# A change to a kernel

A Trainium2 kernel in raw Bass. Each change is traced through the code before it is run; then its result is given, and at the end why.

## The inputs

From the reference program:

~~~python
kernel_name = 'mk_xattn_ffn_d1_seqx_r2_e8bc42'
~~~

The reference program's inputs, by name, type and shape:

~~~text
x: float32 [4, 1024, 512]
ctx_1024: float32 [4, 1024, 512]
mask_BxS2_bf1: bool [4, 1024]
L0_ffn_wqkv: float32 [2, 512, 1536]
L0_ffn_q_scale: float32 [2, 64]
L0_ffn_k_scale: float32 [2, 64]
L0_ffn_wo: float32 [2, 512, 512]
L0_ffn_ln_g: float32 [2, 512]
L0_ffn_ln_b: float32 [2, 512]
L0_ffn_w1: float32 [2, 512, 2730]
L0_ffn_b1: float32 [2, 2730]
L0_ffn_w2: float32 [2, 1365, 512]
L0_ffn_b2: float32 [2, 512]
~~~

## The kernel

This version passes the check below. Parts that the changes do not touch are left out, as marked.

~~~python
import itertools
import numpy as np
import concourse.bass as bass
from concourse import mybir
from concourse.alu_op_type import AluOpType as ALU
F32 = mybir.dt.float32
F32R = mybir.dt.float32r
U8 = mybir.dt.uint8
ACT = mybir.ActivationFunctionType
AX = mybir.AxisListType.X
P = 128
BATCH, SEQ, DIM = 4, 1024, 512
TPB = SEQ // P
TILES = BATCH * TPB
HALF = DIM // 2
KC = DIM // P
HEADS, HD = 8, 64
# ... lines 18 to 20 left out
HC = (HID + P - 1) // P
# ... lines 22 to 24 left out
GROUP = 4
GROUPS = TILES // GROUP
QK_SCALE = 8.0
EPS = 1e-5
NORM_FLOOR = 1e-12
# ... lines 30 to 57 left out
        self.engine, self.passed = engine, {}
    def wait_ge(self, sem, value):
        if value > self.passed.get(id(sem), 0):
            self.passed[id(sem)] = value
            self.engine.wait_ge(sem, value)
# ... lines 63 to 89 left out
def lap(n, ring, by=16):
    return by * (n // ring + 1)
# ... lines 92 to 99 left out
def early_tile(s):
    i, odd = divmod(s - NORMALISE_AT, 2)
    return i if 0 <= i < GROUP and not odd else None
def split_pieces(j):
    return (10, 11) if j == FULL else (j,)
def build(nc, x, ctx, mask, wqkv, q_scale, k_scale, wo, ln_g, ln_b, w1, b1, w2, b2, consts, out):
    S = Sems(nc)
    fixed = Plan(nc, FREE_BASE)
    ident = fixed.tensor("ident", [P, P])
    half_power = fixed.tensor("half_power", [P, 16])
    stats = fixed.tensor("stats", [P, 2, 32])
    small = fixed.tensor("small", [P, 4, 32])
    norm = fixed.tensor("norm", [P, 2, 32])
# ... lines 113 to 144 left out
    B.total = plan.ring("ctx_total", 1, [P, 2, DIM], F32R)
# ... lines 146 to 159 left out
    B.key_put = plan.tensor("key_put", [1, SEQ], F32R)
# ... lines 161 to 169 left out
    attends, ffns = [], []
    for l in range(DEPTH):
        A, sfx = Mem(), f"_{l}"
        plan = Plan(nc, at_late)
        A.kT = plan.tensor("kT" + sfx, [P, 2, PAIRS, SEQ], F32R)
        A.v_rows = plan.tensor("v_rows" + sfx, [P, TPB, HEADS * HD])
        A.qT = plan.ring("qT", 2, [P, 2, DIM], F32R, sfx)
        A.far = plan.tensor("far" + sfx, [P, WIN])
        A.prob = plan.ring("lprob", PAIRS, [P, 2, WIN], F32, sfx)
        A.probT = plan.ring("lprobT", 2, [P, 2, WIN], F32, sfx)
        A.oT = plan.tensor("oT" + sfx, [P, 2, DIM], F32R)
        assert plan.at <= at_gain
        plan = Plan(nc, at_early)
        A.rope_cos = plan.tensor("rope_cos" + sfx, [P, TPB, 2 * HD])
        A.rope_sin = plan.tensor("rope_sin" + sfx, [P, TPB, 2 * HD])
        A.scales = plan.tensor("scales" + sfx, [P, 2 * HD])
        A.h_in = plan.ring("s_in", 2, [P, DIM], F32, sfx)
        A.hT = plan.ring("hT", 2, [P, 2, DIM], F32R, sfx)
        assert plan.at == at_early + ATTEND_FIRST_BYTES <= at_ffn + 2 * BLOCK_BYTES
        A.square = plan.tensor("square" + sfx, [P, 2, DIM])
        A.with_cos = plan.tensor("with_cos" + sfx, [P, 2, DIM])
        A.with_sin = plan.tensor("with_sin" + sfx, [P, 2, DIM])
        A.turned_qk = plan.tensor("turned_qk" + sfx, [P, 2, DIM])
        assert plan.at <= at_out
        plan = Plan(nc, at_out)
        A.res_in = plan.ring("s_res", 2, [P, DIM], F32, sfx)
        A.s_out = plan.ring("a_out", 2, [P, DIM], F32, sfx)
# ... lines 197 to 270 left out
    def rows_bank(l, t):
        return banks[5] if l and t < 2 else banks[1]
    def qk_banks(t):
# ... lines 274 to 279 stand in the diff
        return 2 * d + 1, 2 * d
    def h_in_lap(l, t):
        return 32 * (l * (TILES - GROUP) // 2 + (t - GROUP) // 2 + 1)
# ... lines 283 to 285 left out
    heads16 = lambda s: s.rearrange("p a (h d) -> p (a h) d", d=HD)
    flat = lambda s: s.rearrange("p a n -> p (a n)")
    by_head = lambda s: s.rearrange("p (h d) -> p h d", h=HEADS)
    chunks = lambda s: s.rearrange("p (c n) -> p c n", c=KC)
    lower, upper = slice(0, HD), slice(HD, P)
    half_of = (lower, upper)
    def sync_program(e):
# ... lines 293 to 295 left out
        def load_attend_weights(l):
            if l:
                w.wait_ge(S("down"), GROUP * ((l * GROUPS - 1) * HC + 3))
            wq = wqkv[l].rearrange("(c p) n -> p c n", p=P)
            for order, part in enumerate(PARTS):
                cols = slice(part * DIM, (part + 1) * DIM)
                load(wqkv_raw[:, :, cols], wq[:, :, cols], S("wqkv_in", order))
        def load_out_weights(l):
            if l:
                w.wait_ge(S("down"), GROUP * GROUPS * HC * l)
                w.wait_ge(S("u"), GROUPS * HC * l)
            load(wo_raw[:, :, :], wo[l].rearrange("(c p) n -> p c n", p=P), S("wqkv_in", 3))
        def wait_stored(l, feed, t):
            for i in (t, t - 1) if t else (t,):
                n = l * TILES + i
                if feed == "ffn":
                    w.wait_ge(S("a_store", n % 2), lap(n, 2))
                elif l:
                    w.wait_ge(S("f_store", (n - TILES) % GROUP), lap(n - TILES, GROUP))
                else:
                    w.wait_ge(S("s_store", i % 2), lap(i, 2))
# ... lines 317 to 331 left out
        def band():
# ... lines 333 to 335 left out
            for s in range(TILES + 7):
                if s + 1 < TILES:
                    band_load(s + 1)
                if s < TILES and s % TPB == 0:
                    w.wait_ge(S("key_put"), s // TPB)
# ... lines 341 to 371 left out
        def start_attend(l):
            A = attends[l]
            if l:
                w.wait_ge(S("down"), GROUP * ((l * GROUPS - 1) * HC + 5))
# ... lines 376 to 389 left out
        def attend(l):
# ... lines 391 to 399 left out
            if l:
                w.wait_ge(S("down"), GROUP * GROUPS * HC * l)
                w.wait_ge(S("f_out"), base)
                for i in range(GROUP):
                    w.wait_ge(S("f_store", i), lap(base - GROUP + i, GROUP))
# ... lines 405 to 411 left out
            for s in range(TILES + 3):
# ... lines 413 to 418 left out
                if i is not None:
                    w.wait_ge(S("norm_sum"), base + s)
# ... lines 421 to 424 left out
                for p in range(PAIRS):
                    if (s, p) == (TILES - 1, PAIRS - 1):
                        w.wait_ge(S("qk_projected"), base + TILES)
                        w.wait_ge(S("early_store"), 16 * GROUP * (l + 1))
# ... lines 429 to 432 left out
                    if (s, p) == (TILES - 6, 0):
                        if l:
                            w.wait_ge(S("down"), GROUP * GROUPS * HC * l)
                        else:
                            w.wait_ge(S("s_normed"), TILES)
                            for k in (0, 1):
                                w.wait_ge(S("x1_store", k), lap(TILES - 2 + k, 2))
                                w.wait_ge(S("s_store", k), lap(TILES - 2 + k, 2))
# ... lines 441 to 445 left out
                    if (s, p) == (TILES + 1, 0):
                        w.wait_ge(S("k_turned"), base + TILES)
# ... lines 448 to 471 left out
        def ffn(l):
# ... lines 473 to 478 left out
            def load_residual(t):
                n, (b, r) = base + t, rows(t)
                if n >= GROUP:
                    w.wait_ge(S("f_store", n % GROUP), lap(n - GROUP, GROUP))
# ... lines 483 to 495 left out
            for k in (0, 1):
                w.wait_ge(S("a_store", k), lap(base + TILES - 2 + k, 2))
# ... lines 498 to 540 left out
        for i in range(GROUP):
            w.wait_ge(S("f_store", i), lap(DEPTH * TILES - GROUP + i, GROUP))
    def tensor_program(e):
# ... lines 544 to 554 left out
        def band_mix(t):
# ... lines 556 to 565 left out
            total = B.total[t // TPB % 2]
            e.matmul(bank, B.even[t % 2][:, :], total[:, 0, :], start=False, stop=False)
            e.matmul(bank, B.even[t % 2][:, :], total[:, 1, :], start=False, stop=True).then_inc(S("mix"), 1)
# ... lines 569 to 576 left out
        def band_turn_ctx(t):
            w.wait_ge(S("ctx_in", t % 3), lap(t, 3))
            w.wait_ge(S("keyT_low"), t)
            transposes(banks[0], B.ctx_in[t % 3], KC, S("ctx_turned"))
        def band_scores(t):
# ... lines 582 to 585 left out
            w.wait_ge(S("score_max"), t - 1)
            w.wait_ge(S("ones"), 2)
            w.wait_ge(S("key_put"), t // TPB + 1)
# ... lines 589 to 593 left out
        def band_total(t):
# ... lines 595 to 599 left out
            e.matmul(bank_pair[:, 0, :], B.ones[:, :], B.ctx_sum[:, :], start=True, stop=True).then_inc(S("total"), 1)
        def turn_first_rows(l):
            n = l * TILES
            w.wait_ge(S("s_in", n % 2), lap(n, 2, 32))
# ... lines 604 to 608 left out
        def project(l, t, first, last):
            A, base = attends[l], l * TILES
            n = base + t
            for at in range(first, last):
                part, (c, i) = PARTS[at // 12], divmod(at % 12, 3)
                bank = banks[0] if part == 2 else qk_banks(t)[:, part, :]
                if (c, i) == (0, 0):
                    w.wait_ge(S("hT_low"), n + 1)
                    w.wait_ge(S("attend_weight_high"), KC * (4 * l + at // 12 + 1))
                    if part == 2:
                        w.wait_ge(S("v_rows"), n)
                        w.wait_ge(S("a_out"), base + max(0, t - 3))
                        if t == 0:
                            w.wait_ge(S("f_out") if l else S("keyT_low"), base - 3 if l else TILES)
                    elif t > 1:
                        w.wait_ge(S("with_sin"), 2 * n - 1 + part)
                    elif t:
                        w.wait_ge(S("f_out") if l else S("x1") if part else S("total_low"),
                                  base - 2 + part if l else TILES if part else BATCH)
                    elif l:
                        w.wait_ge(S("gate") if part else S("u"), l * GROUPS * HC - 1 + part)
                    else:
                        w.wait_ge(S("score_max"), TILES)
                cols = slice(part * DIM, (part + 1) * DIM)
                ins = e.matmul(bank, A.hT[n % 2][:, i % 2, c * P:(c + 1) * P], (wqkv_l if i == 2 else wqkv_h)[:, c, cols],
                               start=(c, i) == (0, 0), stop=(c, i) == (KC - 1, 2))
                if (c, i) == (KC - 1, 2) and part:
                    ins.then_inc(S("v_projected") if part == 2 else S("qk_projected"), 1)
# ... lines 637 to 655 left out
        def attend(l):
            A, base = attends[l], l * TILES
            def turn_h(t):
                n = base + t
                w.wait_ge(S("s_in", n % 2), lap(n, 2, 32))
# ... lines 661 to 668 left out
            def turn_q(t):
                n = base + t
                w.wait_ge(S("qk_scaled"), 2 * n + 1)
                w.wait_ge(S("hT_low"), base + min(t + 3, TILES))
                if t >= 1:
                    wait_copied(n - 1, 0, 1)
                transposes(banks[1], A.turned_qk[:, 0, :], KC, S("q_turned"))
# ... lines 676 to 684 left out
            def scores(t, d):
# ... lines 686 to 691 left out
                if t == 0 and d == 0:
                    w.wait_ge(S("u") if l else S("score_max"), GROUPS * HC * l if l else TILES)
                    w.wait_ge(S("with_sin"), 2 * n + 2)
# ... lines 695 to 707 left out
            def wait_scaled(n, p, i):
                if p not in LATE_PAIRS:
                    w.wait_ge(S("pscaled"), PAIRS * n + p + 1)
                elif i:
# ... lines 712 to 726 left out
            def mix(t, d):
# ... lines 728 to 733 left out
                for turned, p in enumerate(duo(d)):
                    wait_copied(n, d, turned + 1)
                    for j in range(tiles):
                        for i, half in enumerate(half_of):
                            h = 2 * p + i
                            ins = e.matmul(banks[5][half, p * P:(p + 1) * P],
                                           A.v_rows[:, k - tiles + 1 + j, h * HD:(h + 1) * HD],
# ... lines 741 to 754 left out
            for s in range(TILES + 3):
                t, tail = s - 2, s - 3
                live, ended = 0 <= t < TILES, 0 <= tail < TILES
                inside = 1 < s < TILES
                if s == 0:
# ... lines 760 to 772 stand in the diff
                    if live:
                        scores(t, d)
                    if inside:
                        project(l, s, PROJECTED[d][0], PROJECTED[d][1])
# ... lines 777 to 784 left out
                    if mixing:
                        turn_probabilities(*turned)
                    if (s, d) == (2, 0):
                        turn_h(3)
                    if inside and d == 0:
                        project(l, s, PROJECTED[0][1], PROJECTED[0][2])
# ... lines 791 to 800 left out
                    if d and 2 <= s <= TILES:
                        turn_q(s - 1)
# ... lines 803 to 809 left out
                    if inside and d:
                        project(l, s, PROJECTED[1][1], PROJECTED[1][2])
                    if mixing:
                        mix(*turned)
                    if (s, d) == (TILES + 2, 0):
                        up(l, 0, 1, 0)
        def turn_early(l, t):
            n = l * TILES + t
            w.wait_ge(S("early_again"), 16 * GROUP * (l + 1))
            if t < 2:
                w.wait_ge(S("with_sin"), 2 * (l + 1) * TILES - 1 + t)
# ... lines 821 to 849 left out
        def ffn(l):
            Fm, base, step = ffns[l], l * TILES, l * GROUPS * HC
            def down(g, j):
# ... lines 853 to 856 left out
                for i in range(GROUP):
# ... lines 858 to 874 left out
                    ins.then_inc(S("down"), 1)
# ... lines 876 to 899 left out
    def scalar_program(e):
# ... lines 901 to 903 left out
        def attend_split_begin(l, order):
            _, low, raw = attend_weight((PARTS + ("wo",))[order])
            w.wait_ge(S("wqkv_in", order), 16 * (l + 1))
            copy(low, raw).then_inc(S("attend_weight_round"), KC)
        def attend_split_finish(l, order):
            high, _, raw = attend_weight((PARTS + ("wo",))[order])
            w.wait_ge(S("attend_weight_low"), KC * (4 * l + order + 1))
            copy(high, raw).then_inc(S("attend_weight_high"), KC)
# ... lines 912 to 931 left out
        def band_total(t):
# ... lines 933 to 935 left out
            w.wait_ge(S("total"), b + 1)
            w.wait_ge(S("mix"), TPB * (b - 1))
            copy(B.total[b % 2][:, 0, :], bank_pair[:, 0, :]).then_inc(S("total_high"), 1)
# ... lines 939 to 947 left out
        def band_turn_ctx(t):
# ... lines 949 to 952 left out
            w.wait_ge(S("ctx_in", t % 3), lap(t, 3))
# ... lines 954 to 956 left out
        def band_put_stream(t):
            w.wait_ge(S("x1_offset"), t + 1)
            if t >= 2:
                w.wait_ge(S("s_store", t % 2), lap(t - 2, 2))
            normalise(B.s_out[t % 2][:, :], B.x1_out[t % 2][:, :], B.moments[:, 4 + t % 4, :]).then_inc(S("s_normed"), 1)
        def band_exponentials(t):
            n, sm, p = window(t)[2], B.soft[:, t % 8, :], B.prob[t % 2]
            w.wait_ge(S("score_max"), t + 1)
            w.wait_ge(S("probT_turned"), t - 1)
            e.activation(p[:, 0:n], B.score[:, 0:n], ACT.Exp, bias=sm[:, 0:1], scale=-1.0,
                         accum_out=sm[:, 3:4]).then_inc(S("prob"), 1)
            w.wait_ge(S("mix"), t - 1)
            e.activation(B.even[t % 2][:, :], B.masked_diag[:, :], ACT.Exp, bias=sm[:, 0:1],
# ... lines 970 to 974 left out
        def split_h(l, t):
            A, n = attends[l], l * TILES + t
            w.wait_ge(S("h_turned"), n + 1)
            w.wait_ge(S("qk_projected"), n - 1)
# ... lines 979 to 984 stand in the diff
            w.wait_ge(S("masked_diag"), 1)
            for s in range(TILES + 7):
# ... lines 987 to 991 left out
                if s == TILES + 5:
                    split_h(0, 1)
                if 0 <= s - 4 < TILES:
                    band_split_probabilities(s - 4)
                if s == TILES + 2:
                    split_h(0, 0)
                if 0 <= s - 2 < TILES:
                    band_turn_query(s - 2)
                if 0 <= s - 1 < TILES:
# ... lines 1001 to 1006 stand in the diff
                    band_exponentials(s - 3)
                if 0 <= s - 1 < TILES:
                    band_normalise_query(s - 1)
        def attend(l):
            A, base = attends[l], l * TILES
            def wait_phase():
                if l:
                    w.wait_ge(S("down"), GROUP * GROUPS * HC * l)
                    w.wait_ge(S("f_out"), base)
# ... lines 1016 to 1033 stand in the diff
                prob = A.prob[h // 2][:, h % 2, 0:cols]
                w.wait_ge(S("lmax"), u + 1)
                e.activation(prob, prob, ACT.Exp, bias=sm[:, h:h + 1], scale=-1.0,
# ... lines 1037 to 1042 left out
            def split_k(t):
                n, cols = base + t, slice(t % TPB * P, (t % TPB + 1) * P)
                w.wait_ge(S("k_turned"), n + 1)
# ... lines 1046 to 1069 left out
            for s in range(TILES + 3):
                t, tail = s - 2, s - 3
                live, ended = 0 <= t < TILES, 0 <= tail < TILES
                for d in (0, 1):
# ... lines 1074 to 1081 stand in the diff
                        for h in range(4 * d, 4 * d + 4):
                            probabilities(t, h)
                    if 0 <= turned[0] < TILES:
                        copy_turned(*turned)
                    if (s, d) == (TILES, 1):
                        split_normalised(l, 0, early_bank(0))
# ... lines 1088 to 1095 stand in the diff
                    if (s, d) == (1, 1):
                        keep_v(1)
# ... lines 1098 to 1107 stand in the diff
                            ffn_split_begin(l, j)
                        if (s, d) == finish:
                            ffn_split_finish(l, j)
# ... lines 1111 to 1132 left out
        def split_u(l, g, j):
# ... lines 1134 to 1136 left out
            w.wait_ge(S("down"), GROUP * (q - 2))
            if stacked(g, j):
                copy(turned_u(l, g, j)[0:n, :, :],
                     Fm.u[q % 2][0:n, :].unsqueeze(1).to_broadcast([n, 2, GROUP * P])).then_inc(S("uT_high"), 1)
            else:
                copy(turned_u(l, g, j)[0:n, 0, :], Fm.u[q % 2][0:n, :]).then_inc(S("uT_high"), 1)
        def ffn(l):
            for g in range(GROUPS):
                for j in range(HC):
# ... lines 1146 to 1157 left out
                    if l + 1 < DEPTH and g == GROUPS - 1 and 5 <= j:
                        order, finish = divmod(j - 5, 2)
                        if finish:
                            attend_split_finish(l + 1, order)
                        else:
                            attend_split_begin(l + 1, order)
                    if l + 1 < DEPTH and (g, j) == (GROUPS - 1, 9):
                        split_h(l + 1, 0)
# ... lines 1166 to 1169 left out
    def vector_program(e):
        w = Waits(e)
        settled = itertools.count(1)
        def settle(ins):
            ins.then_inc(S("vector_settled"), 1)
            w.wait_ge(S("vector_settled"), next(settled))
        def low(to, source, high, done):
            e.tensor_tensor(to, source, high.bitcast(F32), ALU.subtract).then_inc(done, 1)
        def attend_split(l, order, quarter=None):
            _, lo, raw = attend_weight((PARTS + ("wo",))[order])
            done = KC * (4 * l + order)
            if quarter is None:
                w.wait_ge(S("attend_weight_round"), done + KC)
                e.tensor_tensor(lo, raw, lo.bitcast(F32), ALU.subtract).then_inc(S("attend_weight_low"), KC)
            else:
                w.wait_ge(S("attend_weight_round"), done + (KC if l else quarter + 1))
                low(lo[:, quarter, :], raw[:, quarter, :], lo[:, quarter, :], S("attend_weight_low"))
        def ffn_split(l, j, third=None):
            for piece in split_pieces(j):
# ... lines 1189 to 1192 left out
                else:
                    cols = slice(third * DIM, (third + 1) * DIM)
                    ins = e.tensor_tensor(lo[:, cols], raw[:, cols], lo[:, cols].bitcast(F32), ALU.subtract)
                    if third == 2:
                        ins.then_inc(S("ffn_weight_low"), 1)
        def band_moments(source, st, name, t):
            settle(e.bn_stats(st[:, 0:6], source))
            e.bn_aggr(st[:, 12:14], st[:, 0:6]).then_inc(S(name + "_moments"), 1)
        def band_query_statistics(t):
            w.wait_ge(S("x_in", t % 7), lap(t, 7))
            band_moments(B.x_in[t % 7][:, :], B.moments[:, t % 4, :], "x", t)
        def band_denominators(t):
# ... lines 1205 to 1207 left out
            settle(e.scalar_tensor_tensor(out=sm[:, 4:5], in0=sm[:, 2:3], scalar=float(SEQ), in1=sm[:, 3:4],
                                          op0=ALU.mult, op1=ALU.add))
            e.reciprocal(sm[:, 5:6], sm[:, 4:5]).then_inc(S("band_rden"), 1)
        def band_total(t):
            if t % TPB < TPB - 1:
                return
            total = B.total[t // TPB % 2]
            w.wait_ge(S("total_high"), t // TPB + 1)
            low(total[:, 1, :], bank_pair[:, 0, :], total[:, 0, :], S("total_low"))
        def band_add_x(t):
# ... lines 1218 to 1220 left out
            if t >= 2:
                w.wait_ge(S("x1_store", t % 2), lap(t - 2, 2))
                w.wait_ge(S("s_normed"), t - 1)
            e.scalar_tensor_tensor(out=x1[:, :], in0=(banks[5], bank_pair[:, 1, :])[t % 2], scalar=sm[:, 5:6],
                                   in1=B.x_in[t % 7][:, :], op0=ALU.mult, op1=ALU.add).then_inc(S("x1"), 1)
# ... lines 1226 to 1239 left out
        def band_exponents(t):
# ... lines 1241 to 1244 left out
            e.tensor_tensor_reduce(B.score[:, 0:n], banks[2 + t % 2][:, 0:n], B.outside[:, off:off + n], -BAND_SCALE, -MASKED,
                                   ALU.add, ALU.min, B.soft[:, t % 8, 0:1]).then_inc(S("score_max"), 1)
        def split_first_rows(l):
            n = l * TILES
# ... lines 1249 to 1260 stand in the diff
                    band_split_probabilities(s - 4)
                if s == TILES + 2:
                    split_first_rows(0)
# ... lines 1264 to 1271 left out
                if 0 <= s - WEIGHTS_AT - 3 < 4 * KC:
                    attend_split(0, *divmod(s - WEIGHTS_AT - 3, KC))
        def attend(l):
            A, base = attends[l], l * TILES
            def split_h(t):
                n = base + t
                h = A.hT[n % 2]
                w.wait_ge(S("hT_high"), n + 1)
                low(h[:, 1, :], rows_bank(l, t), h[:, 0, :], S("hT_low"))
            def divide(t, p):
                n, sm, cols = base + t, small[:, (base + t) % 2, :], reach(t)[2]
# ... lines 1283 to 1287 left out
                if p in LATE_PAIRS:
                    ins = e.tensor_scalar(prob[:, 1, 0:cols], prob[:, 1, 0:cols], inverse[:, 1:2], None, ALU.mult)
                else:
                    ins = e.tensor_tensor(prob[:, :, 0:cols], prob[:, :, 0:cols],
                                          inverse.unsqueeze(2).to_broadcast([P, 2, cols]), ALU.mult)
                ins.then_inc(S("pscaled"), 1)
            def maximum(t, h):
                n, cols, sm = base + t, reach(t)[2], small[:, (base + t) % 2, :]
# ... lines 1296 to 1299 left out
                e.tensor_tensor_reduce(A.prob[h // 2][:, h % 2, 0:cols], quad[:, pair_banks(h // 2) + h % 2, 0:cols],
                                       A.far[:, WIN - cols:], 1.0, BIG, ALU.add, ALU.min, sm[:, h:h + 1]).then_inc(S("lmax"), 1)
# ... lines 1302 to 1304 left out
                w.wait_ge(S("qT_high"), n + 1)
                low(q[:, 1, :], banks[1], q[:, 0, :], S("qT_low"))
            def split_k(t):
# ... lines 1308 to 1325 stand in the diff
                low(A.oT[:, 1, :], banks[5], A.oT[:, 0, :], S("oT_low"))
            def add_residual(t):
                n = base + t
                w.wait_ge(S("wo_done"), n + 1)
                w.wait_ge(S("s_res", n % 2), lap(n, 2))
                if n >= 2:
                    w.wait_ge(S("a_store", n % 2), lap(n - 2, 2))
                e.tensor_tensor(A.s_out[n % 2][:, :], banks[0], A.res_in[n % 2][:, :], ALU.add).then_inc(S("a_out"), 1)
            for s in range(TILES + 3):
                t, tail = s - 2, s - 3
                live, ended = 0 <= t < TILES, 0 <= tail < TILES
                for d in (0, 1):
                    early = early_tile(s) if d else None
                    if d and ended:
                        split_out(tail)
                    if live:
                        for h in range(4 * d, 4 * d + 4):
# ... lines 1343 to 1352 stand in the diff
                        split_normalised(l, 0, early_bank(0))
                        split_normalised(l, 1, early_bank(1))
                    if live:
# ... lines 1356 to 1359 left out
                        for third in range(3):
                            if steps[third] == (s, d):
                                ffn_split(l, j, third)
# ... lines 1363 to 1379 stand in the diff
                        add_residual(tail - 1)
                    if (s, d) == (TILES, 1):
# ... lines 1382 to 1385 left out
        def early_centre(l, t):
            n, square = l * TILES + t, attends[l].square
            st = stats[:, t % 2, :]
            w.wait_ge(S("early_in"), 32 * (l * GROUP + t + 1))
            settle(e.bn_stats(st[:, 0:6], square[:, 0, :]))
# ... lines 1391 to 1393 left out
            settle(e.scalar_tensor_tensor(out=square[:, 1, :], in0=square[:, 0, :], scalar=st[:, 12:13], in1=ffns[l].gain[:, :],
                                          op0=ALU.subtract, op1=ALU.mult))
        def early_scale(l, t):
            h = attends[l].square[:, 1, :]
            w.wait_ge(S("ln_rstd"), l * TILES + t + 1)
            e.scalar_tensor_tensor(out=h, in0=h, scalar=stats[:, t % 2, 15:16], in1=ffns[l].shift[:, :], op0=ALU.mult,
                                   op1=ALU.add).then_inc(S("ln_normed"), 1)
        def moments(l, t):
# ... lines 1402 to 1404 left out
            settle(e.bn_stats(st[:, 0:6], Fm.h_in[n % 2][:, :]))
            e.bn_aggr(st[:, 12:14], st[:, 0:6]).then_inc(S("ln_moments"), 1)
        def normalise(l, t):
# ... lines 1408 to 1412 left out
            settle(e.scalar_tensor_tensor(out=h, in0=Fm.h_in[n % 2][:, :], scalar=st[:, 12:13], in1=Fm.gain[:, :],
                                          op0=ALU.subtract, op1=ALU.mult))
            w.wait_ge(S("ln_rstd"), n + 1)
            e.scalar_tensor_tensor(out=h, in0=h, scalar=st[:, 15:16], in1=Fm.shift[:, :], op0=ALU.mult,
                                   op1=ALU.add).then_inc(S("ln_normed"), 1)
# ... lines 1418 to 1422 left out
        def make_u(l, g, j):
# ... lines 1424 to 1427 left out
            e.scalar_tensor_tensor(out=Fm.u[q % 2][0:n, :], in0=up_bank(2 * (g * HC + j) + 1)[0:n, :],
                                   scalar=Fm.bias1[0:n, 0, j:j + 1], in1=Fm.gate[q % 2][0:n, :], op0=ALU.add,
                                   op1=ALU.mult).then_inc(S("u"), 1)
# ... lines 1431 to 1435 left out
        def ffn(l):
            Fm, base, step = ffns[l], l * TILES, l * GROUPS * HC
            def finish_group(g):
                for i in range(GROUP):
# ... lines 1440 to 1442 left out
                    w.wait_ge(S("down"), GROUP * (step + g * HC + FULL) + i + 1)
                    e.tensor_tensor(res, y_banks[i], res, ALU.add).then_inc(S("f_out"), 1)
            for g in range(GROUPS):
                for j in range(HC):
# ... lines 1447 to 1460 left out
                    if l + 1 < DEPTH and g == GROUPS - 1 and j in (5, 7, 9):
                        attend_split(l + 1, (j - 5) // 2)
# ... lines 1463 to 1469 left out
    def pool_program(e):
        w = Waits(e)
        settled = itertools.count(1)
        def settle(ins):
            ins.then_inc(S("pool_settled"), 1)
            w.wait_ge(S("pool_settled"), next(settled))
        def band_add_to_sum(t):
            w.wait_ge(S("sum_in", t % 2), lap(t, 2))
            if t % TPB == 0:
                w.wait_ge(S("total"), t // TPB)
                ins = e.tensor_scalar(B.ctx_sum[:, :], B.sum_in[t % 2][:, :], 1.0, 0.0, ALU.mult, ALU.add)
            else:
                w.wait_ge(S("ctx_sum"), t)
                ins = e.tensor_tensor(B.ctx_sum[:, :], B.ctx_sum[:, :], B.sum_in[t % 2][:, :], ALU.add)
            ins.then_inc(S("ctx_sum"), 1)
        def reciprocal_deviation(st, name, n):
            w.wait_ge(S(name + "_moments"), n + 1)
            settle(e.tensor_scalar(st[:, 14:15], st[:, 13:14], 1.0, EPS, ALU.mult, ALU.add))
            return e.tensor_tensor(st[:, 15:16], st[:, 14:15], half_power[:, 0:1], ALU.pow)
        def band_offset(t, at, name):
            st = B.moments[:, at + t % 4, :]
            settle(reciprocal_deviation(st, name, t))
            e.tensor_scalar(st[:, 14:15], st[:, 12:13], st[:, 15:16], -1.0, ALU.mult,
                            ALU.mult).then_inc(S(name + "_offset"), 1)
# ... lines 1494 to 1498 left out
        def band_masks(t):
            if t % TPB == 0:
                b = t // TPB
# ... lines 1502 to 1507 stand in the diff
            e.memset(B.ones[:, :], 1.0).then_inc(S("ones"), 1)
            w.wait_ge(S("ident_in"), 16)
            e.tensor_scalar(B.masked_diag[:, :], ident[:, :], -MASKED, 2 * MASKED, ALU.mult, ALU.add).then_inc(S("masked_diag"), 1)
            w.wait_ge(S("ones"), 1)
            e.tensor_scalar(B.one_row[:, :], B.ones[0:1, :], 1.0, 0.0, ALU.mult, ALU.add).then_inc(S("ones"), 1)
            for s in range(TILES + 7):
                if s > 4:
                    for t in sums_at(s):
# ... lines 1516 to 1521 stand in the diff
                    band_ctx_low(s - 1)
                if 0 <= s - 2 < TILES:
                    band_masks(s - 2)
                if s <= 4:
                    for t in sums_at(s):
# ... lines 1527 to 1537 stand in the diff
                    w.wait_ge(S("f_out"), base)
                    w.wait_ge(S("f_store", 0), lap(base - GROUP, GROUP))
                else:
                    w.wait_ge(S("mix"), TILES)
                    w.wait_ge(S("x1"), TILES)
            def divide(t, p):
                n, cols, sm = base + t, reach(t)[2], small[:, (base + t) % 2, :]
# ... lines 1545 to 1556 stand in the diff
                w.wait_ge(S("with_cos"), 2 * n + part + 1)
                w.wait_ge(S("with_sin"), 2 * n + part + 1)
                w.wait_ge(S("k_turned") if part else S("q_turned"), n)
                for a, b in ((0, h2), (h2, 0)):
                    e.tensor_tensor(turned[:, :, a:a + h2], cos[:, :, a:a + h2], sin[:, :, b:b + h2],
                                    ALU.add).then_inc(S("rotated"), 1)
            def scale_rotated(t, part):
# ... lines 1564 to 1586 stand in the diff
                    divide(t, 3)
                if early_tile(s) is not None:
                    inverse_deviation(l, early_tile(s))
        def inverse_deviation(l, t):
            reciprocal_deviation(stats[:, t % 2, :], "ln", l * TILES + t).then_inc(S("ln_rstd"), 1)
        def ffn(l):
            Fm, base = ffns[l], l * TILES
            def residual(t):
# ... lines 1595 to 1598 left out
                else:
                    w.wait_ge(S("res_in", n % GROUP), lap(n, GROUP))
                w.wait_ge(S("bias2_in"), 16 * (l + 1))
                e.tensor_tensor(res, res, Fm.bias2[:, :], ALU.add).then_inc(S("res_bias"), 1)
                if l == DEPTH - 1:
# ... lines 1604 to 1606 left out
                    e.tensor_tensor(res, res, (Fm.x1_last if is_last(l, t) else Fm.x1_in)[:, :], ALU.add).then_inc(S("res_x1"), 1)
# ... lines 1608 to 1623 left out
def shape_constants():
# ... lines 1625 to 1629 left out
    half_idx = np.arange(0, HD, 2, dtype=f)
    inv_freq = f(1.0) / f(10000.0) ** (half_idx / f(HD))
    t = np.arange(SEQ, dtype=f)
    freqs = t[:, None] * inv_freq[None, :]
    base = (half_idx + f(0.4 * HD)) / f(1.4 * HD)
    power = (t - f(SEQ // 2)) / f(128.0)
    scale = base[None, :] ** power[:, None]
    cos, sin = np.cos(freqs), np.sin(freqs)
    c, s = [], []
    for sc, m in ((scale, -QK_SCALE), (f(1.0) / scale, 1.0)):
        c += [cos * sc * f(m), cos * sc * f(m)]
        s += [sin * sc * f(m), -sin * sc * f(m)]
    tile = lambda parts: np.ascontiguousarray(
        np.concatenate(parts, 1).astype(f).reshape(TPB, P, 2 * HD).transpose(1, 0, 2))
    return {"ident": np.eye(P, dtype=f), "zeros": np.zeros((BATCH, DIM), f), "outside": outside, "far": far,
            "rope_cos": tile(c), "rope_sin": tile(s)}
# ... lines 1646 to 1664 left out
~~~

## The check

Each version is built for the chip and then run in the instruction-level simulator with its race detector on. The run must end, and the outputs must be finite and agree with the reference within bounds. A version can fail by a data race, a semaphore race, a deadlock, NaN or inf, wrong values, a read of memory that it has not written, or a refusal by the build. The simulator fills memory that was never written with NaN and refuses most reads of bytes that still belong to an earlier tile.

## Change 1, to the kernel above

~~~diff
--- before.py
+++ after.py
@@ -274,6 +274,8 @@
         return bank_pair if t else quad[:, 2:4, :]
     def rotated_tile(s):
         return 0 if s == 0 else s - 1 if 2 <= s <= TILES else None
+    def rotated_by_gpsimd(l, t, part):
+        return 4 * (l * TILES + t) + 2 * (part + 1) - 2 * (l + ((t, part) > (0, 0)))
     def pair_banks(p):
         return 2 - 2 * (p % 2)
     def duo(d):
@@ -760,13 +762,13 @@
                     turn_h(1)
                     project(l, 0, 0, 12)
                 if s == 1:
-                    project(l, 1, 12, 36)
+                    project(l, 1, 12, 24)
                     turn_h(2)
+                    project(l, 1, 24, 36)
+                    turn_q(0)
                     project(l, 1, 0, 6)
-                    turn_q(0)
-                    project(l, 1, 6, 9)
                     turn_k(0)
-                    project(l, 1, 9, 12)
+                    project(l, 1, 6, 12)
                 for d in (0, 1):
                     turned = (t, 0) if d else (t - 1, 1)
                     mixing = 0 <= turned[0] < TILES
@@ -979,6 +981,20 @@
             if n == 0:
                 w.wait_ge(S("scores"), TILES - 1)
             copy(A.hT[n % 2][:, 0, :], rows_bank(l, t)).then_inc(S("hT_high"), 1)
+        def square(l, t):
+            n = l * TILES + t
+            w.wait_ge(S("qk_projected"), n + 1)
+            w.wait_ge(S("norm_sum"), n)
+            if t == 0 and l:
+                w.wait_ge(S("down"), GROUP * GROUPS * HC * l)
+            elif t == 0:
+                w.wait_ge(S("score_max"), TILES)
+                w.wait_ge(S("total"), BATCH)
+                w.wait_ge(S("key_put"), BATCH)
+            i = early_tile(t)
+            if i is not None:
+                w.wait_ge(S("early_store"), 16 * (l * GROUP + i + 1))
+            e.activation(flat(attends[l].square[:, :, :]), flat(qk_banks(t)), ACT.Square).then_inc(S("squared"), 1)
         def band():
             w.wait_ge(S("half_power"), 1)
             e.activation(small[:, 0, 0:16], half_power[:, :], ACT.Exp).then_inc(S("table"), 1)
@@ -1001,6 +1017,8 @@
                     band_turn_ctx(s - 1)
                 if 0 <= s - 6 < TILES:
                     band_put_stream(s - 6)
+                if s == TILES + 4:
+                    square(0, 0)
                 if 0 <= s + SUM_AHEAD - 1 < TILES:
                     band_total(s + SUM_AHEAD - 1)
                 if 0 <= s - 3 < TILES:
@@ -1016,18 +1034,6 @@
                 else:
                     w.wait_ge(S("mix"), TILES)
                     w.wait_ge(S("x1"), TILES)
-            def square(t):
-                n = base + t
-                w.wait_ge(S("qk_projected"), n + 1)
-                w.wait_ge(S("norm_sum"), n)
-                if t == 0 and l:
-                    w.wait_ge(S("down"), GROUP * GROUPS * HC * l)
-                elif t == 0:
-                    wait_phase()
-                i = early_tile(t)
-                if i is not None:
-                    w.wait_ge(S("early_store"), 16 * (l * GROUP + i + 1))
-                e.activation(flat(A.square[:, :, :]), flat(qk_banks(t)), ACT.Square).then_inc(S("squared"), 1)
             def probabilities(t, h):
                 n, cols, sm = base + t, reach(t)[2], small[:, (base + t) % 2, :]
                 u = 8 * n + h
@@ -1074,8 +1080,8 @@
                     turned = (t, 0) if d else (t - 1, 1)
                     if l and (s, d) == (0, 0):
                         split_h(l, 1)
-                    if d == 0 and rotated_tile(s) is not None:
-                        square(rotated_tile(s))
+                    if d == 0 and rotated_tile(s) is not None and (l or s):
+                        square(l, rotated_tile(s))
                     if d and ended:
                         split_out(tail)
                     if live:
@@ -1088,8 +1094,14 @@
                         split_normalised(l, 1, early_bank(1))
                     if d == 0 and s < TILES and s != 1:
                         keep_v(s)
+                    if l and (s, d) == (0, 0):
+                        e.activation(small[:, 0, 0:16], half_power[:, :], ACT.Exp).then_inc(S("table"), 1)
                     if d == 0 and 1 <= s < TILES - 1:
                         split_h(l, s + 1)
+                    if l and (s, d) == (2, 0):
+                        attend_split_begin(l, 3)
+                    if l and (s, d) == (3, 0):
+                        attend_split_finish(l, 3)
                     if d and 1 <= s <= TILES:
                         split_q(s - 1)
                         split_k(s - 1)
@@ -1098,10 +1110,6 @@
                     if (s, d) == (TILES, 1):
                         split_normalised(l, 2, early_bank(2))
                         split_normalised(l, 3, early_bank(3))
-                    if l and (s, d) == (1, 1):
-                        attend_split_begin(l, 3)
-                    if l and (s, d) == (2, 1):
-                        attend_split_finish(l, 3)
                     for j, begin, finish in ((0, (TILES - 5, 0), (TILES - 2, 0)), (1, (TILES, 1), (TILES + 1, 1)),
                                              (2, (TILES + 1, 0), None)):
                         if (s, d) == begin:
@@ -1249,12 +1257,18 @@
             h = attends[l].hT[n % 2]
             w.wait_ge(S("hT_high"), n + 1)
             low(h[:, 1, :], rows_bank(l, 0), h[:, 0, :], S("hT_low"))
+        def norm_sum(l, t):
+            n = l * TILES + t
+            w.wait_ge(S("squared"), n + 1)
+            e.tensor_reduce(norm[:, n % 2, 0:16], heads16(attends[l].square[:, :, :]), AX, ALU.add).then_inc(S("norm_sum"), 1)
         def band():
             for s in range(TILES + 7):
                 if 0 <= s - 1 < TILES:
                     band_query_statistics(s - 1)
                 if 0 <= s - 4 < TILES:
                     band_denominators(s - 4)
+                if s == TILES + 4:
+                    norm_sum(0, 0)
                 if 0 <= s - 5 < TILES:
                     band_add_x(s - 5)
                 if 0 <= s - 4 < TILES:
@@ -1308,18 +1322,29 @@
                 n, cols = base + t, slice(t % TPB * P, (t % TPB + 1) * P)
                 w.wait_ge(S("kT_high"), n + 1)
                 low(A.kT[:, 1, :, cols], chunks(banks[4]), A.kT[:, 0, :, cols], S("kT_low"))
-            def norm_sum(t):
-                n = base + t
-                w.wait_ge(S("squared"), n + 1)
-                e.tensor_reduce(norm[:, n % 2, 0:16], heads16(A.square[:, :, :]), AX, ALU.add).then_inc(S("norm_sum"), 1)
             def rope(t, part, to, table, name):
                 n = base + t
                 cols = table[:, t % TPB, part * HD:(part + 1) * HD]
                 w.wait_ge(S("rope_scaled"), 2 * (l + 1))
                 w.wait_ge(S("squared"), n + 1)
-                w.wait_ge(S("rotated"), 4 * (n - 1) + 2 * (part + 1))
+                if t or l:
+                    last = (l, t - 1) if t else (l - 1, TILES - 1)
+                    w.wait_ge(S("rotated"), rotated_by_gpsimd(*last, part))
+                if t == 1 and part:
+                    w.wait_ge(S("first_rotated"), 2 * (l + 1))
                 e.tensor_tensor(by_head(to[:, part, :]), by_head(qk_banks(t)[:, part, :]),
                                 cols.unsqueeze(1).to_broadcast([P, HEADS, HD]), ALU.mult).then_inc(S(name), 1)
+            def rotate_first_keys():
+                n, h2 = base, HD // 2
+                turned, cos, sin = (by_head(x[:, 1, :]) for x in (A.turned_qk, A.with_cos, A.with_sin))
+                w.wait_ge(S("with_cos"), 2 * n + 2)
+                w.wait_ge(S("with_sin"), 2 * n + 2)
+                w.wait_ge(S("k_turned"), n)
+                if l:
+                    w.wait_ge(S("f_store", 0), lap(base - GROUP, GROUP))
+                for a, b in ((0, h2), (h2, 0)):
+                    e.tensor_tensor(turned[:, :, a:a + h2], cos[:, :, a:a + h2], sin[:, :, b:b + h2],
+                                    ALU.add).then_inc(S("first_rotated"), 1)
             def split_out(t):
                 n = base + t
                 w.wait_ge(S("oT_high"), n + 1)
@@ -1343,10 +1368,15 @@
                             maximum(t, h)
                     if (s, d) == (0, 0):
                         split_h(1)
+                    if l and (s, d) == (0, 0):
+                        norm_sum(l, 0)
                     if d == 0 and rotated_tile(s) is not None:
                         rope(rotated_tile(s), 0, A.with_cos, A.rope_cos, "with_cos")
                         rope(rotated_tile(s), 0, A.with_sin, A.rope_sin, "with_sin")
-                        norm_sum(rotated_tile(s))
+                    if d == 0 and rotated_tile(s):
+                        norm_sum(l, rotated_tile(s))
+                    if d == 0 and live and t % TPB == 0:
+                        split_h(s + 1)
                     if early is not None:
                         early_centre(l, early)
                     if (s, d) == (TILES, 1):
@@ -1363,17 +1393,19 @@
                     if d == 0 and rotated_tile(s) is not None:
                         rope(rotated_tile(s), 1, A.with_cos, A.rope_cos, "with_cos")
                         rope(rotated_tile(s), 1, A.with_sin, A.rope_sin, "with_sin")
-                    if d == 0 and 1 <= s < TILES - 1:
+                    if (s, d) == (0, 0):
+                        rotate_first_keys()
+                    if d == 0 and 1 <= s < TILES - 1 and not (live and t % TPB == 0):
                         split_h(s + 1)
+                    for quarter in range(KC):
+                        if l and (s, d) == (2, 1):
+                            attend_split(l, 3, quarter)
                     if d and 1 <= s <= TILES:
                         split_q(s - 1)
                     if early is not None:
                         early_scale(l, early)
                     if d and 1 <= s <= TILES:
                         split_k(s - 1)
-                    for quarter in range(KC):
-                        if l and (s, d) == (1 + quarter // 2, 1):
-                            attend_split(l, 3, quarter)
                     if d and ended and s != TILES - 1:
                         add_residual(tail)
                     if (s, d) == (TILES, 0):
@@ -1502,6 +1534,18 @@
                 w.wait_ge(S("mask_in"), 16 * (b + 1))
                 w.wait_ge(S("scores"), t)
                 e.tensor_scalar(B.key_put[:, :], B.key_mask[:, :], HIDDEN, -HIDDEN, ALU.mult, ALU.add).then_inc(S("key_put"), 1)
+        def scale_tables(l):
+            A = attends[l]
+            w.wait_ge(S("rope_in"), 64 * (l + 1))
+            spread = A.scales[:, :].unsqueeze(1).to_broadcast([P, TPB, 2 * HD])
+            for table in (A.rope_cos, A.rope_sin):
+                e.tensor_tensor(table[:, :, :], table[:, :, :], spread, ALU.mult).then_inc(S("rope_scaled"), 1)
+        def inverse_norm(l, t):
+            n = l * TILES + t
+            nm = norm[:, n % 2, :]
+            w.wait_ge(S("norm_sum"), n + 1)
+            settle(e.tensor_scalar(nm[:, 0:16], nm[:, 0:16], NORM_FLOOR ** 2, 0.0, ALU.max, ALU.add))
+            e.tensor_tensor(nm[:, 16:32], nm[:, 0:16], half_power[:, :], ALU.pow).then_inc(S("norm_inverse"), 1)
         def band():
             e.memset(half_power[:, :], -0.5).then_inc(S("half_power"), 1)
             w.wait_ge(S("half_power"), 1)
@@ -1516,6 +1560,9 @@
                         band_add_to_sum(t)
                 if 0 <= s - 1 < TILES:
                     band_offset(s - 1, 0, "x")
+                if s == TILES + 4:
+                    scale_tables(0)
+                    inverse_norm(0, 0)
                 if 0 <= s - 5 < TILES:
                     band_offset(s - 5, 4, "x1")
                 if 0 <= s - 1 < TILES:
@@ -1527,11 +1574,6 @@
                         band_add_to_sum(t)
         def attend(l):
             A, base = attends[l], l * TILES
-            def scale_tables():
-                w.wait_ge(S("rope_in"), 64 * (l + 1))
-                spread = A.scales[:, :].unsqueeze(1).to_broadcast([P, TPB, 2 * HD])
-                for table in (A.rope_cos, A.rope_sin):
-                    e.tensor_tensor(table[:, :, :], table[:, :, :], spread, ALU.mult).then_inc(S("rope_scaled"), 1)
             def wait_phase():
                 if l:
                     w.wait_ge(S("down"), GROUP * GROUPS * HC * l)
@@ -1545,12 +1587,6 @@
                 prob = A.prob[p][:, 0, 0:cols]
                 w.wait_ge(S("rden"), PAIRS * n + p + 1)
                 e.tensor_scalar(prob, prob, sm[:, 16 + 2 * p:17 + 2 * p], None, ALU.mult).then_inc(S("pscaled_pool"), 1)
-            def inverse_norm(t):
-                n = base + t
-                nm = norm[:, n % 2, :]
-                w.wait_ge(S("norm_sum"), n + 1)
-                settle(e.tensor_scalar(nm[:, 0:16], nm[:, 0:16], NORM_FLOOR ** 2, 0.0, ALU.max, ALU.add))
-                e.tensor_tensor(nm[:, 16:32], nm[:, 0:16], half_power[:, :], ALU.pow).then_inc(S("norm_inverse"), 1)
             def rotate(t, part):
                 n, h2 = base + t, HD // 2
                 turned, cos, sin = (by_head(x[:, part, :]) for x in (A.turned_qk, A.with_cos, A.with_sin))
@@ -1564,23 +1600,30 @@
                 n = base + t
                 turned = by_head(A.turned_qk[:, part, :])
                 inverse = norm[:, n % 2, 16 + part * HEADS:16 + (part + 1) * HEADS]
-                w.wait_ge(S("rotated"), 4 * n + 2 * (part + 1))
+                w.wait_ge(S("rotated"), rotated_by_gpsimd(l, t, part))
+                if part and t == 0:
+                    w.wait_ge(S("first_rotated"), 2 * (l + 1))
                 w.wait_ge(S("norm_inverse"), n + 1)
                 e.tensor_tensor(turned, turned, inverse.unsqueeze(2).to_broadcast([P, HEADS, HD]),
                                 ALU.mult).then_inc(S("qk_scaled"), 1)
-            scale_tables()
+            if l:
+                scale_tables(l)
             wait_phase()
             for s in range(TILES + 3):
                 t = s - 2
                 live, rotating = 0 <= t < TILES, rotated_tile(s)
+                if l and s == 0:
+                    inverse_norm(l, 0)
                 if rotating is not None:
                     rotate(rotating, 0)
                 if live:
                     divide(t, 1)
+                if rotating:
+                    inverse_norm(l, rotating)
                 if rotating is not None:
-                    inverse_norm(rotating)
                     scale_rotated(rotating, 0)
-                    rotate(rotating, 1)
+                    if rotating:
+                        rotate(rotating, 1)
                     scale_rotated(rotating, 1)
                 if live:
                     divide(t, 2)
~~~

### Trace

1. The diff in order.
 - `rotated_by_gpsimd`: a count formula for semaphore `rotated`.
 - Tensor s == 1: reorders `turn_h(2)`, k of tile 1, `turn_q(0)`, v of tile 1 and `turn_k(0)`; banks[1], bank_pair, banks[0], banks[4].
 - Scalar: `square` is lifted out with explicit waits; `square(0, 0)` moves to band s = 36.
 - Scalar attend: a second `table` activation for l = 1 on small[:, 0, 0:16]; wo split moves to (2,0) and (3,0).
 - Vector: `norm_sum` is lifted out, with tile 0 in the band (l = 0) or before the ropes (l = 1). `rope` gets new waits. `rotate_first_keys` writes turned_qk[:, 1]. `split_h` is earlier when t % 8 == 0. All wo quarters go to (2,1).
 - Gpsimd: `scale_tables(0)` and `inverse_norm(0, 0)` move to band s = 36; the key rotation of tile 0 is dropped; waits are recounted.

2. Does the count formula match the increments? Gpsimd gives 2 per (t, part) except (l, 0, 1).
 - (0,0,0): 0+2-0 = 2, real 2. (0,0,1): 4-2 = 2, real 2.
 - (0,1,0): 4+2-2 = 4. (0,1,1): 8-2 = 6. (0,31,1): 124+4-2 = 126, the layer total.
 - (1,0,0): 128+2-2 = 128 = 126+2. (1,0,1): 128+4-4 = 128. (1,1,0): 132+2-4 = 130.
 All match.

3. Are with_cos and with_sin protected? `rope(1, 1)` waits `first_rotated` 2(l+1), and the two vector adds supply exactly 2 per layer. `rope(0, .)` of l = 1 uses last = (0, 31): q waits 124+2-2 = 124, k waits 126. Tile 0 of l = 0 has no predecessor. Closed.

4. `rotate_first_keys` reads its own engine's output. The Trainium skill (VectorE page) says DRAIN does not make same-engine read-after-write safe, so a semaphore is needed: `with_cos` and `with_sin` 2n+2 are waited. The old keys' transpose is covered by `k_turned` n. Gpsimd's `scale_rotated(0, 1)` waits `first_rotated` before multiplying. `rotate(1, 1)` on gpsimd waits `k_turned` n, with n = base+1, so the slot is free.

5. Did the writer of turned_qk[:, 1] lose the gpsimd phase wait? The gpsimd one is `mix` and `x1` at TILES for l = 0, and `down`, `f_out`, `f_store 0` for l = 1. Vector itself produces `x1` and `f_out`; `f_store` 0 is repeated explicitly. with_cos and with_sin were already written by vector there. Whether turned_qk covers a buffer that gpsimd alone reads in the band depends on the left-out layout. No printed line shows such an overlap.

6. `square(0, 0)` at scalar s = 36 waits `qk_projected` 1. Is there a cycle? The tile 0 projection wants `hT_low` 1 (vector s = 34, scalar s = 34), weights, and `score_max` 32. If tensor places it after mix(31), that mix needs exponentials at scalar s = 34 and probability splits at s = 35 on scalar and vector. All precede s = 36. x1(31) comes after norm_sum on vector at s = 36, and only k of tile 1 waits it. No cycle in printed lines. The exact weight steps are left out.

7. Destination safety of `square(0, 0)`: it waits `score_max` 32, `total` 4 and `key_put` 4 instead of `mix` and `x1`. B.total is still read by mix(31). Does B.total lie under square? The offsets are left out; the selected waits name ctx_sum, key_mask and score-side buffers, so no overlap is shown.

8. Gpsimd s = 36: `scale_tables(0)` waits `rope_in` 64. If sync loaded the tables only after `s_normed` 32, `x1_offset` 32 (emitted later in the same gpsimd step) would never come. The issuing lines are left out. Evidence: scalar runs `split_h(0, 1)` at s = 37 ahead of `band_put_stream(31)`, so at least the early-region h rows already load before `s_normed` 32. Rope tables share that first early region. Nothing printed shows a cycle, though this remains the least closed point.

9. `inverse_norm(0, 0)` waits `norm_sum` 1, from vector s = 36 before anything that waits gpsimd's s = 36 output. Its internal read-after-write is settled. `scale_rotated` waits `norm_inverse`.

10. norm ring: `norm_sum(1, 0)` writes slot 0, last used by n = 30. Vector had waited, in rope(31, 1), for gpsimd's rotate(30, 1), issued after the settled `inverse_norm` of n = 30. `norm_sum(2)` follows rope(2, 0), which waits for rotate(1, 0), after tile 0's inverse. Columns 16:32 are not written by vector. Closed.

11. Tensor at s = 1: `turn_h(2)` now precedes k's `f_out` base-1 or `x1` wait. Could banks[1] still be a y bank in l = 1? q of tile 1 first waits `hT_low` base+2, supplied by vector's attend `split_h(1)`. That follows every `f_out` add in vector's FIFO order. For l = 0 the same wait frees banks[1] from tile 1. Closed.
 `turn_q(0)` waits `hT_low` base+3: turn_h(2) is already issued, scalar `split_h(l, 2)` at (1,0) needs `qk_projected` n-1 = base+1, and vector splits at (1,0). v of tile 1 is not needed by any of them, since `keep_v(1)` is at (1,1).

12. Vector `split_h(s + 1)` before the k ropes at s = 2, 10, 18, 26. Scalar's split follows probabilities(t, 0..3), copy_turned(t-1, 1) and keep_v(s). The maxima come first on vector. v waits `a_out` base+t-3, given in the previous step. Of the projections of tile `s`, only k waits `with_sin` 2s, now later on vector. At s = 2, `turn_h(3)` follows the first PROJECTED[0] slice; a cycle needs that slice to reach index 24. Its values are left out, but v is 0 to 11 and k is 24 to 35, with the remainder split over three later slices, so k there is unlikely. The index set is complete: s = 1 and all others take the later line, once each.

13. The `table` activation in l = 1 writes small[:, 0, 0:16]. Vector's maxima write there at s = 2, after waiting `hT_high` of later scalar work; the Trainium skill (PSUM page) calls the ScalarE queue strict FIFO. Values are Exp(-0.5), finite, and are overwritten before use. Gpsimd's divide reads columns 16 and up.

14. wo split, l = 1: begin (2,0), four quarters (2,1) waiting round +4, finish (3,0) waiting low +4. Tile 0's `split_out` is at (3,1), after the finish. No reversal of counts.

15. Operands: gpsimd touches only SBUF, `square` reads PSUM and writes fp32 SBUF, and the key adds have SBUF inputs on the same partitions. All legal.

16. No fault is established. The riskiest new access is vector's write of turned_qk keys, closed by the `with_*`, `k_turned`, `f_store` and `first_rotated` waits. The remaining exposure is `rope_in` in the band and the early region's overlap, both behind left-out lines. The forecast is a pass.

Verdict before the run: it passes the check (chance of passing: 80 in 100).

### Result

The version passed the check. It also gave the right result on a Trainium2 chip.

## Why change 1 passed

A near version failed with a data race:

~~~text
RaceCondition: Single-core race (core 0)
WRITE(turned_qk_1_209) without proper synchronization with prior op READ(res_first0_f0_177) that updates f_store0 to 128, but this WRITE only waited on f_store0 >= 112. The prior op is SDMA packets on HWDGE queue of SP (qSPDynamicHW) engines 0,1,2,3,4,5,6,7,8,9,10,11,12,13,14,15 (#508 on engine 0).
Prior Instruction I-1158 :  SP DMACopy wait:S[f_out]>=29 out=[dt.float32@stream2_set+1837056:[[512, 128], [1, 512]]] in=[dt.float32@res_first0_f0_177_set:[[512, 128], [1, 512]]] queue=qSPDynamicHW mode=Copy oob_is_err=True cce_op=AluOpType.bypass single_packet=False ant_dge_precooked=True  update:S[f_store0]+=16
[cut]
~~~

From that version to this one:

~~~diff
--- before.py
+++ after.py
@@ -1341,4 +1341,6 @@
                 w.wait_ge(S("with_sin"), 2 * n + 2)
                 w.wait_ge(S("k_turned"), n)
+                if l:
+                    w.wait_ge(S("f_store", 0), lap(base - GROUP, GROUP))
                 for a, b in ((0, h2), (h2, 0)):
                     e.tensor_tensor(turned[:, :, a:a + h2], cos[:, :, a:a + h2], sin[:, :, b:b + h2],
~~~

The place most easily broken is the first key rotation of layer 1, which moves from gpsimd to vector. On gpsimd, `rotate` followed `wait_phase()`, whose layer-1 branch waits `w.wait_ge(S("f_store", 0), lap(base - GROUP, GROUP))`. Moving the adds to vector leaves that wait on the other engine. `rotate_first_keys` therefore repeats it under `if l:`. With base 32 and GROUP 4 the value is 16 * (28 // 4 + 1) = 128.

The near version differs only by lacking those two lines. Its message names the write of `turned_qk_1_209` against a store that reads `res_first0_f0_177` and raises `f_store0` to 128, while vector had waited only for 112. So the layer-1 `turned_qk` shares bytes with the source of an output store. The store waits `f_out` 29. Vector's own f_out work shows that this row is ready to be stored, not that the DMA has finished reading it. The Trainium skill's DMA page says the full completion count is what shows that a transfer has landed.

The query half stays on gpsimd behind `wait_phase()`. The new counts also agree: `rotated_by_gpsimd` omits two increments per layer, which `first_rotated` supplies on vector.

The trace in hindsight. The forecast was right. Step 5 decided it: it asked which phase waits the moved write lost and found `f_store` 0 repeated; step 16 ranked that access first. Step 5 did not compute the value, 128, and did not name the buffer that the layer-1 wait protects; the overlap it left open was with buffers of the band. The message now shows that `turned_qk_1_209` and `res_first0_f0_177` conflict.

Step 6 is false in "only k of tile 1 waits it": the printed `wait_phase` on scalar and on gpsimd also wait `x1` at TILES. Both come after the band, so no cycle follows.

Step 12's "k there is unlikely" was a guess about left-out PROJECTED values, step 7's account of the waits was inferred, and step 8 rested on left-out `rope_in` loads. The pass settles these doubts for the check: no deadlock or race was reported.

To carry over. When a write moves to another engine, carry over the phase waits that stood before it on the old engine, including the completion of DMAs that still read an earlier tensor in the same bytes, and recompute the count.
